# A change to a kernel

A Trainium2 kernel in Tile for eight cores. Each change is traced through the code before it is run; then its result is given, and at the end why.

## The inputs

From the reference program:

~~~python
kernel_name = 'mk_hybrid_d1_jaxref_r4_fb9d23'
~~~

The reference program's inputs, by name, type and shape, before any split over the cores:

~~~text
L0_attn_a_u: bfloat16 [2, 2048, 256]
L0_attn_a_A_diag: bfloat16 [256]
L0_attn_a_Bmat: bfloat16 [256, 256]
L0_attn_a_Cmat: bfloat16 [256, 256]
L0_attn_a_Dmat: bfloat16 [256, 256]
L0_attn_a_h0: bfloat16 [256]
L0_attn_a_ln_gamma: bfloat16 [256]
L0_attn_a_ln_beta: bfloat16 [256]
L0_attn_b_w_kv_down: bfloat16 [256, 128]
L0_attn_b_w_kv_up: bfloat16 [128, 2048]
L0_attn_b_w_q: bfloat16 [256, 1024]
L0_attn_b_w_out: bfloat16 [1024, 256]
L0_ffn_W_r: bfloat16 [256, 256]
L0_ffn_W_k: bfloat16 [256, 256]
L0_ffn_W_v: bfloat16 [256, 256]
L0_ffn_mu_r: bfloat16 [256]
L0_ffn_mu_k: bfloat16 [256]
~~~

## The kernel

This version passes the check below.

~~~python
from concourse import mybir
import concourse.bass as bass
dt = mybir.dt
AF = mybir.ActivationFunctionType
ALU = mybir.AluOpType
AX = mybir.AxisListType
ET = mybir.EngineType
BF, F16, F32 = dt.bfloat16, dt.float16, dt.float32
CORES = ("core_a", "core_b", "hbm")
SHIFTS = (96.0, 99.0, 103.0, 106.0)
def input_shard_spec():
    return {"L0_attn_b_w_q": (None, CORES)}
def kernel(tc, ins, outs):
    nc = tc.nc
    G = [list(range(8))]
    x, out = ins["L0_attn_a_u"], outs[0]
    V, S, P, T = nc.vector, nc.scalar, nc.gpsimd, nc.tensor
    with tc.sbuf_pool(name="cst", bufs=1) as cst, tc.sbuf_pool(name="act", bufs=1) as act, \
            tc.sbuf_pool(name="wk", bufs=2) as wk, tc.psum_pool(name="ps", bufs=1) as ps:
        pid = nc.partition_id([ET.SP, ET.DVE])
        xt = act.tile([128, 4, 256], BF, name="xt")
        for b in range(2):
            nc.sync.dma_start(out=xt[:].rearrange("p (h b) c -> p h b c", b=2)[:, :, b, :],
                              in_=x[b].rearrange("(h s p) c -> s p h c", h=2, s=8)[bass.ds(pid, 1), :, :, :].rearrange("s p h c -> (s p) h c"))
        nat = {}
        def loadw(nm, key, eng):
            nat[nm] = cst.tile([128, 2, 256], BF, name="nat" + nm)
            eng.dma_start(out=nat[nm][:], in_=ins[key].rearrange("(a p) c -> p a c", p=128))
        def colvec(name, key, eng):
            t = cst.tile([128, 2], BF, name=name)
            eng.dma_start(out=t[:], in_=ins[key].rearrange("(a p) -> p a", p=128))
            return t
        loadw("B", "L0_attn_a_Bmat", nc.scalar)
        av = colvec("av", "L0_attn_a_A_diag", nc.sync)
        loadw("D", "L0_attn_a_Dmat", nc.scalar)
        loadw("C", "L0_attn_a_Cmat", nc.scalar)
        h0 = colvec("h0", "L0_attn_a_h0", nc.sync)
        gam = cst.tile([128, 256], BF, name="gam")
        nc.sync.dma_start(out=gam[:], in_=ins["L0_attn_a_ln_gamma"][:].partition_broadcast(128))
        bet = cst.tile([128, 256], BF, name="bet")
        nc.sync.dma_start(out=bet[:], in_=ins["L0_attn_a_ln_beta"][:].partition_broadcast(128))
        loadw("k", "L0_ffn_W_k", nc.scalar)
        loadw("r", "L0_ffn_W_r", nc.scalar)
        mur = colvec("mur", "L0_ffn_mu_r", nc.sync)
        muk = colvec("muk", "L0_ffn_mu_k", nc.sync)
        loadw("v", "L0_ffn_W_v", nc.sync)
        wd = cst.tile([128, 2, 128], BF, name="wd")
        nc.sync.dma_start(out=wd[:], in_=ins["L0_attn_b_w_kv_down"].rearrange("(a p) c -> p a c", p=128))
        wup = cst.tile([128, 2, 128], BF, name="wup")
        nc.sync.dma_start(out=wup[:, 0, :], in_=ins["L0_attn_b_w_kv_up"][:, bass.ds(pid * 128, 128)])
        nc.sync.dma_start(out=wup[:, 1, :], in_=ins["L0_attn_b_w_kv_up"][:, bass.ds(pid * 128 + 1024, 128)])
        wq = cst.tile([128, 2, 128], BF, name="wq")
        nc.sync.dma_start(out=wq[:], in_=ins["L0_attn_b_w_q"].rearrange("(a p) c -> p a c", p=128))
        wo = cst.tile([128, 8, 256], BF, name="wo")
        nc.sync.dma_start(out=wo[:], in_=ins["L0_attn_b_w_out"].rearrange("(r p) c -> p r c", p=128))
        id16 = cst.tile([128, 128], F16, name="id16")
        idb = cst.tile([128, 128], BF, name="idb")
        P.memset(id16[:], 1.0)
        P.affine_select(out=id16[:], in_=id16[:], pattern=[[-1, 128]], compare_op=ALU.is_equal, fill=0.0, base=0, channel_multiplier=1)
        P.tensor_copy(idb[:], id16[:])
        nh = cst.tile([128, 8], F32, name="nh")
        P.memset(nh[:], -0.5)
        rmask = cst.tile([128, 512], BF, name="rmask")
        P.memset(rmask[:], 1.0)
        P.memset(rmask[:].rearrange("p (k i) -> p k i", i=128)[:, :, 0], 0.0)
        cmask = cst.tile([128, 128], F32, name="cmask")
        P.memset(cmask[:], 0.0)
        P.affine_select(out=cmask[:], in_=cmask[:], pattern=[[-1, 128]], compare_op=ALU.is_ge, fill=-1e30, base=0, channel_multiplier=1)
        zer = cst.tile([128, 128], F32, name="zer")
        P.memset(zer[:], 0.0)
        def pt(shape, dtype, tag):
            return ps.tile(shape, dtype, name="t" + tag, tag=tag, bufs=2 if tag in ("sp", "pp") else 1)
        rot = [0]
        def small(shape, dtype):
            rot[0] += 1
            return pt(shape, dtype, ("pp", "po0", "pp", "po1")[rot[0] % 4])
        held = [False]
        def hold(alloc):
            while alloc is fill_bank and held[0]:
                yield "blocked"
            held[0] = alloc is fill_bank
        def drop(alloc):
            if alloc is fill_bank:
                held[0] = False
        fill_mode = [False]
        def fill_bank(shape, dtype):
            return pt(shape, dtype, "pp")
        def slack(alloc, n):
            for _ in range(n if alloc is fill_bank and fill_mode[0] else 0):
                yield
        def ln_rstd(mv, k, name):
            ve = wk.tile([128, k], F32, name=name + "ve", bufs=1)
            V.tensor_scalar(ve[:], mv[:, :, 1], 1e-5, None, op0=ALU.add)
            rs = wk.tile([128, k], F32, name=name + "rs", bufs=1)
            P.tensor_tensor(rs[:], ve[:], nh[:, 0:k], op=ALU.pow)
            return rs
        def stats(mv_ap, src):
            st = wk.tile([128, 6], F32, name="st", bufs=6)
            V.bn_stats(st[:], src)
            V.bn_aggr(mv_ap, st[:])
        def wtrans(nm, tag):
            tp = pt([128, 2, 256], BF, tag)
            for a in range(2):
                for c in range(2):
                    T.transpose(tp[:, c, a * 128:(a + 1) * 128], nat[nm][:, a, c * 128:(c + 1) * 128], idb[:])
            return tp
        mv = act.tile([128, 4, 2], F32, name="mv1")
        for n in range(4):
            stats(mv[:, n, :], xt[:, n, :])
        rs = ln_rstd(mv, 4, "l1")
        wT = {}
        tp = wtrans("B", "pp")
        wT["B"] = cst.tile([128, 2, 256], BF, name="wTB")
        S.copy(wT["B"][:], tp[:])
        xn = wk.tile([128, 4, 256], F16, name="xn1", bufs=1)
        for n in range(4):
            V.tensor_scalar(xn[:, n, :], xt[:, n, :], mv[:, n, 0:1], rs[:, n:n + 1], op0=ALU.subtract, op1=ALU.mult)
        u1 = act.tile([128, 2, 512], F16, name="u1")
        tps = [pt([128, 512], F16, "po0"), pt([128, 512], F16, "po1")]
        for n in range(4):
            for c in range(2):
                T.transpose(tps[c][:, n * 128:(n + 1) * 128], xn[:, n, c * 128:(c + 1) * 128], id16[:])
        S.copy(u1[:, 0, :], tps[0][:])
        V.tensor_copy(u1[:, 1, :], tps[1][:])
        aa = cst.tile([128, 2], F32, name="aa")
        S.activation(aa[:], av[:], AF.Softplus)
        V.tensor_scalar(aa[:], aa[:], -1.0, None, op0=ALU.mult)
        adec = cst.tile([128, 2, 512], F32, name="adec")
        for a in range(2):
            S.mul(adec[:, a, :], rmask[:], aa[:, a:a + 1])
        hT = act.tile([128, 2, 512], BF, name="hT")
        pb = pt([128, 2, 512], F32, "sp")
        for a in range(2):
            for c in range(2):
                T.matmul(pb[:, a, :], lhsT=wT["B"][:, c, a * 128:(a + 1) * 128], rhs=u1[:, c, :], start=(c == 0), stop=(c == 1))
        for a in range(2):
            V.tensor_tensor_scan(hT[:, a, :], adec[:, a, :], pb[:, a, :], 0.0, ALU.mult, ALU.add)
        E = act.tile([128, 8], BF, name="E")
        V.tensor_copy(E[:].rearrange("p (a b h) -> p a h b", a=2, b=2), hT[:].rearrange("p a (h b i) -> p a h b i", h=2, b=2)[:, :, :, :, 127])
        EA = act.tile([128, 8, 8], BF, name="EA")
        with tc.collective(replica_groups=G, shared_outs=[EA[:]], sems=1) as cc:
            inc = cc.remote_dma_broadcast_einops(EA[:], E[:], remote_sem=cc.sems[0], repeat="R p f -> S p R f")
            cc.wait_inc(cc.sems[0], inc, acquire=[EA[:]])
        apw = cst.tile([128, 2, 128], BF, name="apw")
        ch0 = act.tile([128, 4, 17], F32, name="ch0")
        ch1 = act.tile([128, 4, 17], F32, name="ch1")
        P.memset(ch0[:, :, 0:1], 0.0)
        ap32 = cst.tile([128, 2, 128], F32, name="ap32")
        for a in range(2):
            V.tensor_tensor_scan(ap32[:, a, :], aa[:, a:a + 1].to_broadcast([128, 128]), zer[:], 1.0, ALU.mult, ALU.add)
            P.tensor_copy(ch0[:, 2 * a:2 * a + 2, 1:17], ap32[:, a, 127:128].unsqueeze(2).to_broadcast([128, 2, 16]))
            P.tensor_copy(ch1[:, 2 * a:2 * a + 2, 0], h0[:, a:a + 1].to_broadcast([128, 2]))
        S.copy(apw[:], ap32[:])
        for nm in ("D", "C"):
            tp = wtrans(nm, "pp")
            wT[nm] = cst.tile([128, 2, 256], BF, name="wT" + nm)
            S.copy(wT[nm][:], tp[:])
        py = pt([128, 4, 256], F32, "sp")
        for n in range(4):
            for c in range(2):
                T.matmul(py[:, n, :], lhsT=u1[:, c, n * 128:n * 128 + 128], rhs=wT["D"][:, c, :], start=(c == 0 and n % 2 == 0), stop=False, skip_group_check=True)
            for c in range(2):
                T.matmul(py[:, n, :], lhsT=hT[:, c, n * 128:n * 128 + 128], rhs=wT["C"][:, c, :], start=False, stop=False, skip_group_check=True)
        man = tc.manual_schedule(engines={ET.PE, ET.Activation, ET.DVE, ET.Pool})
        man.__enter__()
        V.tensor_copy(ch1[:, :, 1:17].rearrange("p q (t s) -> p q t s", t=2), EA[:].rearrange("p s (q t) -> p q t s", t=2))
        HI = act.tile([128, 4, 17], F32, name="HI")
        V.tensor_tensor_scan(HI[:].rearrange("p q k -> p (q k)"), ch0[:].rearrange("p q k -> p (q k)"),
                             ch1[:].rearrange("p q k -> p (q k)"), 0.0, ALU.mult, ALU.add)
        hin = act.tile([128, 4, 2], F32, name="hin")
        V.tensor_copy(hin[:], HI[:, :, 0:16].rearrange("p q (t s) -> p q t s", t=2)[:, :, :, bass.ds(pid, 1)].rearrange("p q t o -> p q (t o)"))
        g = act.tile([128, 4, 256], F32, name="g")
        cor = act.tile([128, 4, 2, 128], BF, name="cor")
        for n in (0, 2, 1, 3):
            for c in range(2):
                V.tensor_scalar(cor[:, n, c, :], apw[:, c, :], hin[:, 2 * c + n % 2, n // 2:n // 2 + 1], None, op0=ALU.mult)
            for c in range(2):
                T.matmul(py[:, n, :], lhsT=cor[:, n, c, :], rhs=wT["C"][:, c, :], start=False, stop=(c == 1), skip_group_check=True)
        for n in (0, 2, 1, 3):
            S.activation(g[:, n, :], py[:, n, :], AF.Gelu)
        for nm, mu in (("k", muk), ("r", mur)):
            muf = cst.tile([128, 2, 2], F32, name="muf" + nm)
            P.tensor_copy(muf[:, :, 0], mu[:])
            P.tensor_scalar(muf[:, :, 1], mu[:], -1.0, 1.0, op0=ALU.mult, op1=ALU.add)
            tp = wtrans(nm, "pp")
            wa = cst.tile([128, 2, 256], F16, name="wA" + nm)
            wb = cst.tile([128, 2, 256], F16, name="wB" + nm)
            for c in range(2):
                S.mul(wa[:, c, :], tp[:, c, :], muf[:, c, 0:1])
                S.mul(wb[:, c, :], tp[:, c, :], muf[:, c, 1:2])
            wT[nm] = (wa, wb)
        tp = wtrans("v", "pp")
        wT["v"] = cst.tile([128, 2, 256], BF, name="wTv")
        S.mul(wT["v"][:], tp[:], 0.5)
        tp = pt([128, 2, 128], BF, "pp")
        for c in range(2):
            T.transpose(tp[:, c, :], wd[:, c, :], idb[:])
        wdT = cst.tile([128, 2, 128], BF, name="wdT")
        S.copy(wdT[:], tp[:])
        tp = pt([128, 2, 256], F32, "pp")
        for c in range(2):
            T.matmul(tp[:, c, :], lhsT=wdT[:, c, :], rhs=wup[:].rearrange("p a f -> p (a f)"), start=True, stop=True)
        wkv = cst.tile([128, 2, 256], F16, name="wkv")
        S.copy(wkv[:], tp[:])
        x1 = act.tile([128, 4, 256], F32, name="x1")
        x2 = act.tile([128, 4, 256], F32, name="x2")
        x3 = act.tile([128, 4, 256], F32, name="x3")
        ob = act.tile([128, 4, 256], BF, name="ob")
        def ssm_out(t, alloc):
            nm = f"l2{t}"
            mv = act.tile([128, 1, 2], F32, name="mv" + nm)
            stats(mv[:, 0, :], g[:, t, :])
            rs = ln_rstd(mv, 1, nm)
            lim = wk.tile([128, 2], F32, name="lim")
            V.tensor_scalar(lim[:, 0:1], mv[:, :, 1], 0.0, 1e6, op0=ALU.is_ge, op1=ALU.mult)
            z = wk.tile([128, 256], F32, name="z1")
            V.scalar_tensor_tensor(z[:], g[:, t, :], mv[:, 0, 0:1], gam[:], op0=ALU.subtract, op1=ALU.mult)
            yield
            yield from slack(alloc, 1)
            V.tensor_scalar(lim[:, 1:2], lim[:, 0:1], -1.0, None, op0=ALU.mult)
            z2 = wk.tile([128, 256], F32, name="z2")
            V.scalar_tensor_tensor(z2[:], z[:], rs[:, 0:1], bet[:], op0=ALU.mult, op1=ALU.add)
            V.tensor_scalar(z2[:], z2[:], lim[:, 0:1], lim[:, 1:2], op0=ALU.min, op1=ALU.max)
            V.tensor_tensor(x1[:, t, :], z2[:], xt[:, t, :], op=ALU.add)
            yield from slack(alloc, 1)
        def to_chan(xin, t, nm, dst, alloc, mark=None):
            mv = act.tile([128, 1, 2], F32, name="mv" + nm)
            stats(mv[:, 0, :], xin[:, t, :])
            rs = ln_rstd(mv, 1, nm)
            yield 12
            yield from slack(alloc, 1)
            xn = wk.tile([128, 256], F16, name="xn", bufs=3)
            V.tensor_scalar(xn[:], xin[:, t, :], mv[:, 0, 0:1], rs[:, 0:1], op0=ALU.subtract, op1=ALU.mult)
            if alloc is fill_bank:
                yield mark
            yield from hold(alloc)
            tp = alloc([128, 2, 128], F16)
            for c in range(2):
                T.transpose(tp[:, c, :], xn[:, c * 128:(c + 1) * 128], id16[:])
            yield 3
            V.tensor_copy(dst, tp[:])
            drop(alloc)
        FA = {}
        sent = set()
        def ffn(xin, t, dst, nm, alloc):
            f = act.tile([128, 2, 129], F16, name=f"f{nm}{t}")
            yield from to_chan(xin, t, f"{nm}{t}", f[:, :, 1:129], alloc, "norm")
            fl = act.tile([128, 2], F16, name=f"fl{nm}{t}")
            V.tensor_copy(fl[:], f[:, :, 128])
            fa = FA[nm, t] = act.tile([128, 9, 2], F16, name=f"FA{nm}{t}")
            yield
            with tc.collective(replica_groups=G, shared_outs=[fa[:, 1:9, :]], sems=1) as cc:
                inc = cc.remote_dma_broadcast_einops(fa[:, 1:9, :], fl[:], remote_sem=cc.sems[0], repeat="R p f -> S p R f")
                cc.wait_inc(cc.sems[0], inc, acquire=[fa[:, 1:9, :]])
            sent.add((nm, t))
            if t < 2:
                P.memset(fa[:, 0, :], 0.0)
            else:
                V.tensor_copy(fa[:, 0, :], FA[nm, t - 2][:, 8, :])
            ka = act.tile([128, 2, 128], BF, name=f"ka{nm}{t}")
            yield from hold(alloc)
            pkr = alloc([128, 4, 128], F32)
            pk, pr = pkr[:, 0:2, :], pkr[:, 2:4, :].rearrange("p a b -> p (a b)")
            wA, wB = wT["k"]
            rA, rB = wT["r"]
            for d in range(2):
                for c in range(2):
                    T.matmul(pk[:, d, :], lhsT=wA[:, c, d * 128:(d + 1) * 128], rhs=f[:, c, 1:129], start=(c == 0 and d == 0), stop=False, skip_group_check=True)
            for c in range(2):
                T.matmul(pr, lhsT=f[:, c, 1:129], rhs=rA[:, c, :], start=False, stop=False, skip_group_check=True)
            yield 5
            yield from slack(alloc, 2)
            V.tensor_copy(f[:, :, 0], fa[:, bass.ds(pid, 1), :].rearrange("p o c -> p (o c)"))
            yield from slack(alloc, 1)
            for d in range(2):
                for c in range(2):
                    T.matmul(pk[:, d, :], lhsT=wB[:, c, d * 128:(d + 1) * 128], rhs=f[:, c, 0:128], start=False, stop=(c == 1), skip_group_check=True)
            for c in range(2):
                T.matmul(pr, lhsT=f[:, c, 0:128], rhs=rB[:, c, :], start=False, stop=(c == 1), skip_group_check=True)
            yield 6
            rk = wk.tile([128, 2, 128], BF, name="rk")
            if alloc is small:
                S.activation(rk[:], pk, AF.Relu)
            else:
                V.tensor_scalar(rk[:], pk, 0.0, None, op0=ALU.max)
            V.tensor_tensor(ka[:], rk[:], pk, op=ALU.mult)
            th = wk.tile([128, 256], F16, name="th")
            yield from slack(alloc, 2)
            S.activation(th[:], pr, AF.Tanh, scale=0.5)
            drop(alloc)
            yield 6
            yield from hold(alloc)
            pv = alloc([128, 256], F32)
            for d in range(2):
                T.matmul(pv[:], lhsT=ka[:, d, :], rhs=wT["v"][:, d, :], start=(d == 0), stop=(d == 1))
            fo = wk.tile([128, 256], F32, name="fo")
            yield
            V.scalar_tensor_tensor(fo[:], th[:], 1.0, pv[:], op0=ALU.add, op1=ALU.mult)
            drop(alloc)
            V.tensor_tensor(dst[:, t, :], fo[:], xin[:, t, :], op=ALU.add)
        XA = [act.tile([128, 8, 2, 128], F16, name=f"XA{t}") for t in range(4)]
        def pre(t, alloc):
            yield from ssm_out(t, alloc)
            yield
            yield from ffn(x1, t, x2, "f1", alloc)
            yield
            xa = act.tile([128, 2, 128], F16, name=f"xa{t}")
            yield from to_chan(x2, t, f"l4{t}", xa[:], alloc)
            yield
            with tc.collective(replica_groups=G, shared_outs=[XA[t][:]], sems=1) as cc:
                inc = cc.remote_dma_broadcast_einops(XA[t][:], xa[:], remote_sem=cc.sems[0], repeat="R p c f -> S p R c f")
                cc.wait_inc(cc.sems[0], inc, acquire=[XA[t][:]])
        def warm(n):
            w = pt([128, 512], F32, "sp")
            while n > 0:
                k = min(n, 4) * 128
                T.matmul(w[:, 0:k], lhsT=idb[:], rhs=rmask[:, 0:k], start=True, stop=True)
                n -= 4
        def run(gens, idle=False):
            while gens:
                n = 0
                for gn in list(gens):
                    try:
                        v = next(gn)
                        n = max(n, v if isinstance(v, int) else 0)
                    except StopIteration:
                        gens.remove(gn)
                if idle and n:
                    warm(n)
        run([pre(0, small), pre(2, small)])
        pres = {1: pre(1, fill_bank), 3: pre(3, fill_bank)}
        fill_mode[0] = True
        yx = [act.tile([128, 8, 128], BF, name=f"yx{t}") for t in range(4)]
        qT = act.tile([128, 8, 512], F16, name="qT")
        kT = act.tile([128, 8, 512], F16, name="kT")
        vv = act.tile([128, 32, 2, 65], BF, name="vv")
        P.memset(vv[:, :, :, 64], 1.0)
        sums = act.tile([128, 8, 2, 4], F32, name="sums")
        rsum = act.tile([128, 8, 2, 4], F32, name="rsum")
        def blk(r):
            return 2 * (r % 4 // 2) + r // 4
        def proj(r, part, alloc=lambda s, d: pt(s, d, "pp")):
            b, t = r // 4, r % 4
            if part < 2:
                w, dst, sc = ((wq, qT, 0.125), (wkv, kT, 1.0))[part]
                pp = alloc([128, 512], F32)
                for c in range(2):
                    T.matmul(pp[:], lhsT=w[:, c, 0:128], rhs=XA[blk(r)][:, 4 * (t % 2):4 * (t % 2) + 4, c, :], start=(c == 0), stop=(c == 1))
                V.tensor_scalar(dst[:, r, :], pp[:], sc, None, op0=ALU.mult)
            else:
                pp = alloc([128, 4, 2, 64], F32)
                for j in range(4):
                    for c in range(2):
                        T.matmul(pp[:, j, :, :], lhsT=XA[blk(r)][:, 4 * (t % 2) + j, c, :], rhs=wkv[:, c, 128:256], start=(c == 0), stop=(c == 1))
                V.tensor_copy(vv[:, 4 * r:4 * r + 4, :, 0:64], pp[:])
        sps, prs, pos = {}, {}, {}
        def first_block(r):
            s0 = pt([128, 2, 512], F32, "sp")
            sm = wk.tile([128, 2, 128], F32, name="sm")
            for h in range(2):
                hs = slice(64 * h, 64 * h + 64)
                T.matmul(s0[:, h, 0:128], lhsT=qT[hs, r, 0:128], rhs=kT[hs, r, 0:128], start=True, stop=True)
            V.tensor_tensor(sm[:], s0[:, :, 0:128], cmask[:].unsqueeze(1).to_broadcast([128, 2, 128]), op=ALU.add)
            nm_ = wk.tile([128, 2], F32, name="nm_")
            V.tensor_reduce(nm_[:], sm[:], axis=AX.X, op=ALU.max, negate=True)
            return sm, nm_
        def first_block_exp(sm, nm_):
            p0 = wk.tile([128, 2, 128], BF, name="p0")
            for h in range(2):
                S.activation(p0[:, h, :], sm[:, h, :], AF.Exp, bias=nm_[:, h:h + 1])
            return p0
        def first_block_tr(p0, pr):
            tp0 = pt([128, 2, 128], BF, "pp")
            for h in range(2):
                T.transpose(tp0[:, h, :], p0[:, h, :], idb[:])
            V.tensor_copy(pr[:, :, 0:128], tp0[:])
        def qk(u):
            r, kb = u
            b, t = r // 4, r % 4
            d = max(0, kb - 4 * t)
            lo = 128 if (t == 0 and kb == 0) else 128 * d
            sp = pt([128, 2, 512], F32, "sp")
            kr, kc = 4 * b + kb // 4, (kb % 4) * 128
            for h in range(2):
                hs = slice(64 * h, 64 * h + 64)
                T.matmul(sp[:, h, lo:512], lhsT=kT[hs, kr, kc:kc + 128], rhs=qT[hs, r, lo:512], start=True, stop=True)
            sps[u] = (sp, lo)
        def ex(u):
            r, kb = u
            t = r % 4
            sp, lo = sps.pop(u)
            pr = wk.tile([128, 2, 512], BF, name="pr", bufs=6)
            S.activation(pr[:, :, lo:512], sp[:, :, lo:512], AF.Exp, bias=-SHIFTS[t])
            if kb >= 4 * t and not (t == 0 and kb == 0):
                dg = pr[:, :, lo:lo + 128]
                P.affine_select(out=dg, in_=dg, pattern=[[0, 2], [1, 128]], compare_op=ALU.is_ge, fill=0.0, base=0, channel_multiplier=-1)
            prs[u] = pr
        def korder(r):
            t = r % 4
            return list(range(4 * t, 4 * t + 4)) + list(range(4 * t)) if r == 7 else list(range(4 * t + 4))
        def av_(u):
            r, kb = u
            b, t = r // 4, r % 4
            d = max(0, kb - 4 * t)
            if kb == korder(r)[0]:
                pos[r] = [pt([128, 4, 65], F32, f"po{h}") for h in range(2)]
            po, pr = pos[r], prs.pop(u)
            for h in range(2):
                for j in range(d, 4):
                    T.matmul(po[h][:, j, :], lhsT=pr[:, h, j * 128:(j + 1) * 128], rhs=vv[:, 16 * b + kb, h, :],
                             start=(kb == korder(r)[0] and j == 0), stop=(kb == [q for q in korder(r) if q <= 4 * t + j][-1]), skip_group_check=True)
        def norm(r):
            po = pos.pop(r)
            yt = wk.tile([128, 4, 2, 64], BF, name="yt", bufs=3)
            for h in range(2):
                V.tensor_scalar(sums[:, r, h, :], po[h][:, :, 64], 1e-37, None, op0=ALU.max)
            V.reciprocal(rsum[:, r, :, :], sums[:, r, :, :])
            for h in range(2):
                V.tensor_tensor(yt[:, :, h, :], po[h][:, :, 0:64], rsum[:, r, h, :].unsqueeze(2).to_broadcast([128, 4, 64]), op=ALU.mult)
            return yt
        def tail(r, yt):
            ty = pt([128, 4, 128], BF, "pp")
            for j in range(4):
                T.transpose(ty[:, j, :], yt[:, j, :, :].rearrange("p h d -> p (h d)"), idb[:])
            V.tensor_copy(yx[blk(r)][:, 4 * (r % 2):4 * (r % 2) + 4, :], ty[:])
        def attention():
            LAG = 2
            order = list(range(8))
            units = [(r, kb) for r in order for kb in korder(r)]
            N = len(units)
            fbs = {}
            own = [(p, r) for r in order for p in ((0, 1, 3, 2) if r % 4 == 0 else (0, 1, 2))]
            ext = []
            done = set()
            need = {r: min(i for i, u in enumerate(units) if u[0] == r) for r in order}
            def step():
                p, r = own.pop(0)
                n = blk(r)
                while n in pres:
                    pull()
                if p == 3:
                    fbs[r] = first_block(r)
                else:
                    proj(r, p)
                done.add((r, p))
            def upto(r, parts):
                while any((r, p) not in done for p in parts if p != 3 or r % 4 == 0):
                    step()
            turn = [0]
            def pull():
                for gn in ext[:2 if len(done) < 14 else 3]:
                    try:
                        next(gn)
                    except StopIteration:
                        ext.remove(gn)
                        for t in list(pres):
                            if pres[t] is gn:
                                del pres[t]
                return bool(ext)
            for p, r in ((0, 0), (1, 0), (3, 0), (2, 0)):
                own.remove((p, r))
                if p == 3:
                    fbs[r] = first_block(r)
                else:
                    proj(r, p, small)
                done.add((r, p))
            qk(units[0])
            qk(units[1])
            tails = []
            for i in range(0, N + LAG, 2):
                pair = [u for u in (i, i + 1) if u < N]
                first = False
                for u in pair:
                    r, kb = units[u]
                    if kb == 0 and r % 4 == 0:
                        first = True
                        p0 = first_block_exp(*fbs.pop(r))
                    ex(units[u])
                for u in (i + 2, i + 3):
                    if u < N:
                        upto(units[u][0], (0, 1, 3))
                        qk(units[u])
                if first:
                    first_block_tr(p0, prs[units[i]])
                for a in (i - LAG, i - LAG + 1):
                    if a >= 0:
                        ra = units[a][0]
                        upto(ra, (0, 1, 2, 3))
                        av_(units[a])
                        if a + 1 == N or units[a + 1][0] != ra:
                            tails.append((i, ra, norm(ra)))
                    if a % 2 == 0:
                        pull()
                if tails and (tails[0][0] < i or i >= N):
                    _, rt, yt = tails.pop(0)
                    tail(rt, yt)
                    if rt in (1, 5, 3):
                        ext.append(post(blk(rt), fill_bank))
                elif own and blk(own[0][1]) not in pres and need[own[0][1]] <= i + 16:
                    step()
                if own and blk(own[0][1]) not in pres and need[own[0][1]] <= i + 6:
                    step()
                if i in (4, 14):
                    ext.insert(0 if i == 4 else 1, pres[1 if i == 4 else 3])
                pull()
            while tails:
                _, rt, yt = tails.pop(0)
                tail(rt, yt)
            fill_mode[0] = False
            run([post(3, small), check_sums()] + ext, True)
        def post(t, alloc):
            YA = act.tile([128, 8, 128], BF, name=f"YA{t}")
            with tc.collective(replica_groups=G, shared_outs=[YA[:]], sems=1) as cc:
                inc = cc.remote_dma_broadcast_einops(YA[:], yx[t][:], remote_sem=cc.sems[0], rearrange="R p S t -> S p R t")
                cc.wait_inc(cc.sems[0], inc, acquire=[YA[:]])
            if alloc is small:
                yield 32
            else:
                for _ in range(5):
                    yield
            yield from hold(alloc)
            po = alloc([128, 256], F32)
            for r in range(8):
                T.matmul(po[:], lhsT=YA[:, r, :], rhs=wo[:, r, :], start=(r == 0), stop=(r == 7))
                if r == 3:
                    yield from slack(alloc, 1)
            yield 12
            V.tensor_tensor(x3[:, t, :], po[:], x2[:, t, :], op=ALU.add)
            drop(alloc)
            yield 12
            yield from ffn(x3, t, ob, "f2", alloc)
            yield
            while t != 3 and not fill_mode[0] and ("f2", 3) not in sent:
                yield
            OA = act.tile([128, 8, 256], BF, name=f"OA{t}")
            parts = [slice(0, 64), slice(64, 128)] if t == 3 else [slice(0, 128)]
            with tc.collective(replica_groups=G, shared_outs=[OA[q] for q in parts], sems=len(parts)) as cc:
                incs = [cc.remote_dma_broadcast_einops(OA[q], ob[q, t, :], remote_sem=cc.sems[i], repeat="R p f -> S p R f") for i, q in enumerate(parts)]
                for i, q in enumerate(parts):
                    cc.wait_inc(cc.sems[i], incs[i], acquire=[OA[q]])
            for q, eng in zip(parts, (nc.sync, nc.scalar)):
                eng.dma_start(out=out[t % 2, 1024 * (t // 2):1024 * (t // 2) + 1024, :].rearrange("(s p) c -> p s c", p=128)[q], in_=OA[q])
        bad = act.tile([1, 1], mybir.dt.int32, name="bad")
        def check_sums():
            yield
            ok = wk.tile([128, 64], F32, name="ok", bufs=1)
            sv = sums[:].rearrange("p r h j -> p (r h j)")
            V.tensor_scalar(ok[:], sv, 1e-30, None, op0=ALU.is_ge)
            V.scalar_tensor_tensor(ok[:], sv, 1e31, ok[:], op0=ALU.is_le, op1=ALU.mult)
            okm = act.tile([128, 1], BF, name="okm")
            V.tensor_reduce(okm[:], ok[:], axis=AX.X, op=ALU.min)
            okA = act.tile([128, 8], BF, name="okA")
            with tc.collective(replica_groups=G, shared_outs=[okA[:]], sems=1) as cc:
                inc = cc.remote_dma_broadcast_einops(okA[:], okm[:], remote_sem=cc.sems[0], repeat="R p f -> S p (R f)")
                cc.wait_inc(cc.sems[0], inc, acquire=[okA[:]])
            for _ in range(8):
                yield
            pz = small([1, 8], F32)
            T.matmul(pz[:], lhsT=ones[:], rhs=okA[:], start=True, stop=True)
            yield
            V.tensor_reduce(okr[:], pz[:], axis=AX.X, op=ALU.min)
            V.tensor_scalar(bad[:], okr[:], 127.5, None, op0=ALU.is_lt)
        def exact(r):
            b, t = r // 4, r % 4
            yt = wk.tile([128, 4, 2, 64], BF, name="yt", bufs=3)
            for h in range(2):
                hs = slice(64 * h, 64 * h + 64)
                for j in range(4):
                    nk = 4 * t + j + 1
                    sE = fb.tile([128, 2048], F32, name="sE")
                    for c in range(t + 1):
                        w = min(512, nk * 128 - c * 512)
                        pz = pt([128, 512], F32, "pp")
                        T.matmul(pz[:, 0:w], lhsT=qT[hs, r, j * 128:j * 128 + 128], rhs=kT[hs, 4 * b + c, 0:w], start=True, stop=True)
                        V.tensor_copy(sE[:, c * 512:c * 512 + w], pz[:, 0:w])
                    dg = sE[:, (nk - 1) * 128:nk * 128]
                    V.tensor_tensor(dg, dg, cmask[:], op=ALU.add)
                    m = wk.tile([128, 2], F32, name="mE")
                    V.tensor_reduce(m[:, 0:1], sE[:, 0:nk * 128], axis=AX.X, op=ALU.max, negate=True)
                    pE = fb.tile([128, 2048], BF, name="pE")
                    S.activation(pE[:, 0:nk * 128], sE[:, 0:nk * 128], AF.Exp, bias=m[:, 0:1])
                    po = pt([128, 65], F32, "po0")
                    for c in range(t + 1):
                        k4 = min(4, nk - 4 * c)
                        tp = pt([128, 4, 128], BF, "pp")
                        for q in range(k4):
                            T.transpose(tp[:, q, :], pE[:, (4 * c + q) * 128:(4 * c + q + 1) * 128], idb[:])
                        pT = fb.tile([128, 4, 128], BF, name="pT", bufs=2)
                        V.tensor_copy(pT[:, 0:k4, :], tp[:, 0:k4, :])
                        for q in range(k4):
                            kb = 4 * c + q
                            T.matmul(po[:], lhsT=pT[:, q, :], rhs=vv[:, 16 * b + kb, h, :], start=(kb == 0), stop=(kb == nk - 1))
                    V.reciprocal(m[:, 1:2], po[:, 64:65])
                    V.tensor_scalar(yt[:, j, h, :], po[:, 0:64], m[:, 1:2], None, op0=ALU.mult)
            tail(r, yt)
        ones = cst.tile([128, 1], BF, name="ones")
        P.memset(ones[:], 1.0)
        okr = act.tile([1, 1], F32, name="okr")
        attention()
        man.__exit__(None, None, None)
        flag = nc.values_load(bad[0:1, 0:1], min_val=0, max_val=1)
        with tc.If(flag > 0):
            with tc.sbuf_pool(name="fb", bufs=1) as fb:
                for r in range(8):
                    exact(r)
                run([post(0, small), post(2, small)])
                run([post(1, small), post(3, small)])
~~~

## The check

Each version is built for the chip and then run in the instruction-level simulator with its race detector on. The run must end, and the outputs must be finite and agree with the reference within bounds. A version can fail by a data race, a semaphore race, a deadlock, NaN or inf, wrong values, a read of memory that it has not written, or a refusal by the build. The simulator fills memory that was never written with NaN and refuses most reads of bytes that still belong to an earlier tile. Tile gives a tile its slot at its first write; tiles of one tag take their slots in the order in which the code first writes them, while other ready work may be reordered; a deadlock over slots is found when the kernel is built. The race detector takes semaphore waits and drains, with what follows from them, as order. Queue order serves between TensorE's matmuls and transposes, except in the row-tile case below; on another engine it does not order a compute instruction's write after an earlier compute instruction's read, whatever the distance. It also counts as data races, when nothing orders them, two engines on one PSUM bank and 32-partition quadrant, reads included; two matmuls from different row tiles of one tiling mode into one bank and quadrant; and two Pool instructions in which different Q7 cores both read or both write the same 16 partitions, the cores being counted from each operand's start partition. A wait on an engine's compute instruction covers its earlier compute instructions. Most reads of SBUF or PSUM bytes last written under another tensor's name are refused, padding included.

## Change 1, to the kernel above

~~~diff
--- before.py
+++ after.py
@@ -89,10 +89,8 @@
             for _ in range(n if alloc is fill_bank and fill_mode[0] else 0):
                 yield
         def ln_rstd(mv, k, name):
-            ve = wk.tile([128, k], F32, name=name + "ve", bufs=1)
-            V.tensor_scalar(ve[:], mv[:, :, 1], 1e-5, None, op0=ALU.add)
             rs = wk.tile([128, k], F32, name=name + "rs", bufs=1)
-            P.tensor_tensor(rs[:], ve[:], nh[:, 0:k], op=ALU.pow)
+            P.tensor_scalar(rs[:], mv[:, :, 1], 1e-5, -0.5, op0=ALU.add, op1=ALU.pow)
             return rs
         def stats(mv_ap, src):
             st = wk.tile([128, 6], F32, name="st", bufs=6)
~~~

### Trace

1. There is one hunk, in `ln_rstd`. The wk tile `name + "ve"` ([128, k] F32, bufs=1) and the VectorE add that wrote it go away. The Pool `tensor_tensor` pow, which read `ve` and `nh[:, 0:k]`, becomes a Pool `tensor_scalar` reading `mv[:, :, 1]` with immediates 1e-5 and -0.5, op0 add, op1 pow. The output is still `rs` ([128, k] F32, bufs=1). No PSUM tag, collective semaphore or index changes.

2. Shapes. First call: `ln_rstd(mv, 4, "l1")`, with `mv` of [128, 4, 2] F32. `mv[:, :, 1]` is [128, 4], step 2 elements (8 bytes), start byte 4. `rs` is [128, 4]. Middle call: `ssm_out`, `mv` of [128, 1, 2], so input and output are both [128, 1]. Last calls: `to_chan` for "f2" with k=1, the same. Counts match in all of them. The start is a multiple of 4 bytes, as fp32 needs, and partitions come from dim 0 alone.

3. Does the new operand lie where Pool may read? The Trainium skill says GpSimd cannot touch PSUM. `mv` comes from `act.tile`, an SBUF pool, and `rs` from `wk`, also SBUF, so the placement is legal.

4. Is the operation legal on Pool? The printed kernel already issues `P.tensor_scalar(muf[:, :, 1], mu[:], -1.0, 1.0, op0=ALU.mult, op1=ALU.add)`, so the form with two immediates is built on this engine. It also issues `ALU.pow` on Pool in the removed line. The combination of pow with an immediate exponent is not printed elsewhere, and the Trainium skill does not say which ALU operations Pool's `tensor_scalar` takes. Both ingredients are shown working, but the pairing remains the open point.

5. Who writes the bytes first? Words 1 of each pair in `mv` are written by `V.bn_aggr(mv_ap, st[:])` through `stats`. In the first call the loop `for n in range(4)` fills mv[:, 0..3, :] before `ln_rstd`; in the others `stats(mv[:, 0, :], ...)` stands directly before. All 128 partitions and both words are covered under the tile's own name, so no NaN-filled byte is read.

6. Which wait disappears with the add? Formerly bn_aggr to add was a VectorE pair, and add to pow crossed to Pool. Now bn_aggr to Pool crosses directly. Tile tracks RAW by tile access and generates the semaphore wait; `manual_schedule` fixes issue order, and these accesses are not inside a `tile_critical` section with hand-made semaphores. In the l1 case Pool depends on four bn_aggr instructions, and a wait on the last covers the earlier ones.

7. Can a VectorE write hit `mv` while Pool still reads? Within an instance, later uses are reads only: `mv[:, n, 0:1]` as scalar, `mv[:, :, 1]` in `lim`. Reads by two engines on SBUF do not conflict. In the fallback, `post` repeats the names "mvf2{t}" in a one-buffer pool; the release depends on all accessors, which now include the Pool read, so the new bn_aggr waits for it.

8. Could that longer hold on `mv` close a slot cycle? The Pool instruction needs only `mv` and the `rs` slot. A repeated `rs` needs the earlier `rs` readers, which are VectorE instructions already issued well before. No waiting edge points forward, so the hold ends by itself.

9. Pool neighbours: before the first call come memsets, affine_selects and the idb copy; later come muf operations and fa memsets. Every operand of the new instruction starts at partition 0, so core k touches partitions 16k to 16k+15 on both sides. No core-to-core crossing arises.

10. Value: (var + 1e-5) ** -0.5 in both versions. The skill gives Pool's ordinary elementwise path as fp32, and `ve` was fp32, so rounding has the same precision. Operand order of pow: op1 takes the op0 result as base and the second scalar as exponent, like `op0=ALU.subtract, op1=ALU.mult` elsewhere applies scalars on the right. A variance of 0 gives about 316, which is finite.

11. Leftovers: `nh` is now written by `P.memset(nh[:], -0.5)` and never read. It keeps its slot in `cst` and harms nothing. Space in `wk` shrinks.

12. Weighing: no certain fault appeared. The riskiest new access is Pool's read of `mv[:, :, 1]`, closed by the bn_aggr write just before it and Tile's tracked RAW edge. The residual doubt is a refusal of pow in Pool's `tensor_scalar`, which no printed line supports. The version is expected to pass.

Verdict before the run: it passes the check (chance of passing: 80 in 100).

### Result

The version was refused by the build.

~~~text
AssertionError: tensor_scalar on nc.gpsimd: op0=add and op1=pow must each be one of bypass, add, subtract, mult, max, min, is_equal, is_gt, is_ge, is_le, is_lt, the Pool engine's TENSOR_SCALAR op set (neuron-cc: NCC_IXCG966 "Instruction engine check failed (Pool)"; a bit-vector op pair is a Vector-engine-only form there, NCC_IBIR766). not_equal and the bit-vector ops run on nc.vector.tensor_scalar; divide, pow, mod and abs_max on neither engine's tensor_scalar
~~~

## Trying a fix

The build refuses `P.tensor_scalar(rs[:], mv[:, :, 1], 1e-5, -0.5, op0=ALU.add, op1=ALU.pow)`, the line that the change put into `ln_rstd`. The message accepts op0=add on Pool but not op1=pow, and says that pow runs on neither engine's `tensor_scalar`, so moving the line to VectorE would not help. Step 4 left this pairing open, and step 12 still expected a pass. The removed line had pow in a Pool `tensor_tensor`, which the passing kernel built. A repair needs that form again, with `nh` as exponent, while the add stays on Pool and `ve` stays away: the add writes `rs`, and pow rewrites it in place. The other Pool `tensor_scalar`, for `muf`, uses mult and add, both listed.

~~~diff
--- before.py
+++ after.py
@@ -91,5 +91,6 @@
         def ln_rstd(mv, k, name):
             rs = wk.tile([128, k], F32, name=name + "rs", bufs=1)
-            P.tensor_scalar(rs[:], mv[:, :, 1], 1e-5, -0.5, op0=ALU.add, op1=ALU.pow)
+            P.tensor_scalar(rs[:], mv[:, :, 1], 1e-5, None, op0=ALU.add)
+            P.tensor_tensor(rs[:], rs[:], nh[:, 0:k], op=ALU.pow)
             return rs
         def stats(mv_ap, src):
~~~

Pool now gets an add from the listed set and the `tensor_tensor` pow that built before. The new risk is the Pool write of `rs` followed by a Pool read and rewrite; Tile tracks that dependency, and every operand starts at partition 0, so each Q7 core stays on its own 16 partitions. No tile is added, and the F32 intermediate is kept. A second refusal hidden by the first is unlikely. Chance of passing: 93 in 100.

The patched version passed the check.

The run confirms that the add on Pool and the in-place pow on `rs` build and pass the check; the patched version was not run on a chip. The patch cures the fault, since the refused op pair is gone. The `ve` tile and the VectorE add stay removed. Given up is the single instruction: Pool now issues two, the second depending on the first, and `nh` is still needed.

## Why change 1 failed

Both ops of a Pool `tensor_scalar` have to belong to the op set that this instruction takes there, and pow does not; the rule comes from the build's message. Before the change, the epsilon was added by a VectorE `tensor_scalar` with a permitted op, and the power was a Pool `tensor_tensor` whose exponent came from `nh`. Shapes, dtypes and memory play no part in the refusal.

The trace in hindsight. Step 4 went wrong. It noted that "the pairing remains the open point", then leaned on "Both ingredients are shown working". A `tensor_scalar` with mult and add and a `tensor_tensor` with pow were both known to build, but neither shows that pow is taken inside `tensor_scalar`. Step 12 then left a refusal as "residual doubt" and expected a pass.

The printed code did hold a hint. `nh` is filled with -0.5 solely so that pow can take a tensor exponent, and a separate VectorE add precedes it, although the Pool form with two immediates already stands in the `muf` line. That layout pointed to a restriction without proving it; the list of permitted ops appears only in the message.

Steps 2, 3, 5 and 9 hold for shapes, placement, first writes and Pool neighbours. The operand order in step 10 was never tested, because the instruction it describes was not built; the patched version computes the same formula in two instructions and passed. The trace named no second fault, and the run of the patched version showed none.

To carry over. When a change gives a `tensor_scalar` a new op or moves it to another engine, check each of op0 and op1 against that instruction's own op set on that engine; pow accepted in Pool's `tensor_tensor` does not carry over to the `tensor_scalar` of Pool or VectorE.
